# A change to a kernel

A Trainium2 kernel in raw Bass. Each change is traced through the code before it is run; then its result is given, and at the end why.

## The inputs

From the reference program:

~~~python
kernel_name = 'mk_audio_tower_d1_tok_audfeat1024_r4_ddba73'
~~~

The reference program's inputs, by name, type and shape:

~~~text
x: float32 [16, 256, 128]
L0_tok_W: float32 [256, 640]
L0_tok_b: float32 [256]
L0_tok_gamma: float32 [256]
L0_tok_beta: float32 [256]
L0_tok_running_mean: float32 [256]
L0_tok_running_var: float32 [256]
L0_attn_Wq: float32 [256, 256]
L0_attn_Wk: float32 [256, 256]
L0_attn_Wv: float32 [256, 256]
L0_attn_Wo: float32 [256, 256]
L0_attn_bo: float32 [256]
L0_attn_rel_emb: float32 [32, 16]
L0_ffn_w_gate: float32 [768, 256]
L0_ffn_w_up: float32 [768, 256]
L0_ffn_w_down: float32 [256, 768]
~~~

## The kernel

This version passes the check below. Parts that the changes do not touch are left out, as marked.

~~~python
import itertools
import math
from contextlib import ExitStack
import numpy as np
import concourse.bass as bass
from concourse import mybir
F32, F16, BF16 = mybir.dt.float32, mybir.dt.float16, mybir.dt.bfloat16
I16, U16, I32 = mybir.dt.int16, mybir.dt.uint16, mybir.dt.int32
ALU = mybir.AluOpType
ACT = mybir.ActivationFunctionType
X = mybir.AxisListType.X
ABSMAX = bass.bass_isa.ReduceOp.absmax
B, T, D = 16, 256, 128
CTX = 5
N = T - CTX + 1
TT = N // 2
C = 256
H, DH = 16, 16
KT = C // 128
NP = 256
G = 4
INNER, MT = 768, 6
BUCKETS, MAXDIST = 32, 128
LINE = TT - 1 + N
MASKED = -3.0e38
EPS = 1e-5
QMAX, WQMAX, BLOCK = 32767.0, 7.0, 32
FLOOR = 1e-12
CH, UW = 8, 3 * 2 * N
P1_ROWS, P2_ROWS = 65, 66
TWO_ONES = float(np.ones(2, np.float16).view(np.float32)[0])
W_CONV, W_Q, W_K, W_V, W_O, W_GATE, W_UP, W_DOWN = range(8)
def bucket_onehot():
    n = np.arange(-(TT - 1), N)
    large = BUCKETS // 2 + (np.log(np.maximum(n, 1) / (BUCKETS // 2)) / math.log(MAXDIST / (BUCKETS // 2))
                            * (BUCKETS - BUCKETS // 2)).astype(np.int64)
    bucket = np.where(n < BUCKETS // 2, n, np.minimum(large, BUCKETS - 1))
    hot = ((np.arange(BUCKETS)[:, None] == bucket[None, :]) & (n >= 0)[None, :]).astype(np.float32)
    return np.concatenate([hot, hot[:, ::-1]], axis=1)
def audio_tower(nc, x, cw, cb, gamma, beta, rmean, rvar, wq, wk, wv, wo, bo, rel, wg, wu, wd, hot, out):
    with ExitStack() as ctx:
        def sb(name, shape, dt=F32, scope=None):
            return (scope or ctx).enter_context(nc.sbuf_tensor(name, shape, dt))
        def sem(name):
            return ctx.enter_context(nc.semaphore(name))
        ps = ctx.enter_context(nc.psum_tensor("ps", [128, 8, 512], F32))
        line_t = nc.dram_tensor("line_t", (H, LINE), F32)
        line_n = nc.dram_tensor("line_n", (H, LINE), BF16)
        res = nc.dram_tensor("res", (B, TT, 2 * C), F32)
        up_raw = nc.dram_tensor("up_raw", (CH, 2, 128, UW), F32)
        identf = sb("identf", [128, 128])
        x2t = sb("x2t", [128, B, KT, N])
        wscale = sb("wscale", [128, 8])
        winv = sb("winv", [128, 8])
        wgT = sb("wgT", [128, 2, KT, INNER], F16)
        wuT = sb("wuT", [128, 2, KT, INNER], F16)
        wdT = sb("wdT", [128, 2, MT, C], F16)
        amax_x = sb("amax_x", [128, B])
        names = """nhalf_set w_loaded ff_in var_in rstd_out ffT_ps ff_hi ff_lo consts wamax wall wpow winv_s wdq_s wdq_i wdq_w wT_ps wT_hi wT_lo wabs lines_ps lines_sb
            lines_dram bias_in anti_r antib_r flipT_ps flipN_ps biasT_r biasN_r vec_ready cbx_r vec_in ident pool_init dve_init act_init
            x_in xT_ps xh_r xl_r conv_ps relu_r v1_r h_r hb_r bns_r mv_r ve_r rstd_r nb_r xn_r
            xnT_ps xnh_r xnl_r q_ps k_ps v_ps qh_r ql_r kh_r kl_r va_r stack_in
            p1_ps mx_r mT_ps mneg_r mneg_in p2_ps sb_r exp_r pv_ps osb_r oT_ps rc_r on_r onT_ps onh_r onl_r
            wo_ps h2_r spilled bns2_r mv2_r ve2_r rstd2_r nb2_r nm2_r nm_r xn2_r x2T_ps x2_r ax_r
            xi_r xqh_r xq_r ag_r ared par sc_r ap_r ao_r oq_r oh_r ol_r""".split()
        names += [n + str(i) for n in "g_ps g_r u_ps raw_r raw_out raw_in gq_r sig_r sq_r p_r au_r uq_r g2_r o_r".split()
                  for i in range(2)]
        names += [n + str(i) for n in "dn_ps h_in y_r y_out".split() for i in range(4)]
        S = {n: sem(n) for n in names}
        def wait(eng, name, count):
            if isinstance(count, int) and count <= 0:
                return
            eng.wait_ge(S[name], count)
        def from_zero(eng, end, body):
            body(0)
            with eng.Fori(1, end) as i:
                body(i)
        def unregistered(eng, b):
            if not isinstance(b, int):
                eng.wait_ge(S["ident"], 2)
        def valued(eng, count):
            return count if isinstance(count, int) else eng.compute_val(count)
        pa = ctx.enter_context(ExitStack())
        def sba(name, shape, dt=F32):
            return sb(name, shape, dt, pa)
        identb = sba("identb", [128, 128], BF16)
# ... lines 87 to 90 left out
        biasN = sba("biasN", [128, H, N], BF16)
# ... lines 92 to 97 left out
        va = [sba(f"va{i}", [128, 2, H, 32]) for i in range(2)]
        qh, ql, kh, kl = (sba(n, [128, 2, NP], F16) for n in ("qh", "ql", "kh", "kl"))
        mneg = sba("mneg", [H, NP], F16)
# ... lines 101 to 104 left out
        FF, NB = MT * C, MT * C // BLOCK
# ... lines 106 to 111 left out
        flipN = sb("flipN", [128, H, N], BF16, pw)
        anti = sb("anti", [128, TT], F32, pw)
        antib = sb("antib", [128, TT], BF16, pw)
# ... lines 115 to 127 left out
        rstd_line = nc.dram_tensor("rstd_line", (C,), F32)
        def bcast(v):
            return bass.AP(v.tensor, v.offset, [[0, 128], [1, C]])
        def ff_view(i):
            return ff_n[:, i, :].rearrange("p (m c) -> p m c", m=MT if i < 2 else 2)
# ... lines 133 to 144 left out
        banks = [blocks[i:i + 4] for i in range(0, len(blocks), 4)]
        ff_banks = [ff_blocks[i:i + 4] for i in range(0, len(ff_blocks), 4)]
        def bank_dst(group, part):
            n = len(group)
            _, w, k, m, _ = group[0]
            cols = w.shape[3]
            flat = w[:, part, :, :].rearrange("p k c -> p (k c)")
            at = k * cols + m * 128
            return flat[:, at:at + n * 128], n
        def heads(km, i):
            if i < 2:
                return sq_n[:, i, km // 2, :].rearrange("p (s m r) -> p m r s", s=8, m=2)[:, km % 2]
            return sq_n[:, i, km // 2, km % 2 * 128:km % 2 * 128 + 128]
        def square(w, part, km, i):
            cols = w[:, part, km // 2, km % 2 * 128:km % 2 * 128 + 128]
            return cols.rearrange("p (r s) -> p r s", s=8) if i < 2 else cols
        def power(dve, cols, nth):
            dve.wait_ge(S["wall"], nth)
            nc.vector.tensor_scalar(wal[:, cols], wal[:, cols], 1e-30, None, ALU.max).then_inc(S["wpow"], 1)
            dve.wait_ge(S["wpow"], 3 * nth - 2)
            nc.vector.tensor_scalar(wal[:, cols].bitcast(I32), wal[:, cols].bitcast(I32), 0x7F800000, None,
                                    ALU.bitwise_and).then_inc(S["wpow"], 1)
            dve.wait_ge(S["wpow"], 3 * nth - 1)
            nc.vector.tensor_scalar(wscale[:, cols], wal[:, cols], 1.0 / 64, None, ALU.mult).then_inc(S["wpow"], 1)
            dve.wait_ge(S["wpow"], 3 * nth)
            nc.vector.reciprocal(winv[:, cols], wscale[:, cols]).then_inc(S["winv_s"], 1)
        def bias_terms(pool):
            done = itertools.count(1)
            def step(ins):
                ins.then_inc(S["cbx_r"], 1)
                pool.wait_ge(S["cbx_r"], next(done))
# ... lines 176 to 184 left out
        CBX = 2 + 1 + 3 * 3 - 1
        with nc.Block() as block:
            @block.sync
            def _(sp):
                sp.dma_start(hot_s[:], hot).then_inc(S["consts"], 16)
                sp.dma_start(rel_s[:], rel).then_inc(S["consts"], 16)
                sp.dma_start(cw_n[:], cw.rearrange("(o p) k -> p o k", p=128)).then_inc(S["w_loaded"], 16)
                for i, w in enumerate(sq_dram):
                    sp.dma_start(sq_n[:, i], w.rearrange("(k p) c -> p k c", p=128)).then_inc(S["w_loaded"], 16)
                sp.wait_ge(S["lines_sb"], 4)
                sp.dma_start(line_t.ap(), lt_s[:]).then_inc(S["lines_dram"], 16)
                sp.dma_start(line_n.ap(), ln_s[:]).then_inc(S["lines_dram"], 16)
                sp.wait_ge(S["lines_dram"], 32)
                sp.dma_start(flipT[0:TT], bass.AP(line_t, 0, [[1, TT], [LINE, H], [1, N]])).then_inc(S["bias_in"], 16)
                sp.dma_start(flipN[0:TT], bass.AP(line_n, 0, [[1, TT], [LINE, H], [1, N]])).then_inc(S["bias_in"], 16)
# ... lines 200 to 226 left out
            def _(dve):
# ... lines 228 to 249 left out
                for t in (qh, ql, kh, kl):
                    nc.vector.memset(t[:, :, N:NP], 0.0).then_inc(S["dve_init"], 1)
                nc.vector.memset(mneg[:, N:NP], 0.0).then_inc(S["dve_init"], 1)
                dve.wait_ge(S["ident"], 2)
                nc.vector.tensor_copy(identb[:], identf[:]).then_inc(S["dve_init"], 1)
                dve.wait_ge(S["anti_r"], 2)
                nc.vector.tensor_copy(antib[:], anti[:]).then_inc(S["antib_r"], 1)
                power(dve, slice(0, 5), 1)
                dve.wait_ge(S["winv_s"], 1)
# ... lines 259 to 261 left out
                for j, group in enumerate(banks):
# ... lines 263 to 266 left out
                    nc.vector.scalar_tensor_tensor(lo, ps[:, 2 + j, 0:128 * n], winv[:, col:col + 1], hi,
                                                   ALU.mult, ALU.subtract).then_inc(S["wT_lo"], 1)
                for i, w in enumerate((wqT, wkT, wvT, woT)):
                    dve.wait_ge(S["wT_hi"], len(banks) + 4 * i + 4)
                    for km in range(2 * KT):
                        nc.vector.scalar_tensor_tensor(square(w, 1, km, i), heads(km, i), winv[:, 1 + i:2 + i],
                                                       square(w, 0, km, i), ALU.mult, ALU.subtract
                                                       ).then_inc(S["wT_lo"], 1)
                for i in range(H // 2):
                    dve.wait_ge(S["flipN_ps"], i + 1)
                    nc.vector.tensor_copy(biasN[0:TT, 2 * i:2 * i + 2].rearrange("p h n -> p (h n)"),
                                          ps[0:TT, i % 2, 0:2 * N]).then_inc(S["biasN_r"], 1)
            @block.scalar
            def _(act):
                act.dma_start(var[:], rvar.rearrange("(p k) -> p k", p=128)).then_inc(S["var_in"], 16)
                for i, v in enumerate(vec_dram):
                    dst = bc[:, i, :] if i < 4 else vec[:, i - 4, :]
                    act.dma_start(dst, bcast(v)).then_inc(S["vec_in"], 16)
                act.wait_ge(S["vec_ready"], 2)
                act.dma_start(rstd_line.ap().rearrange("(p k) -> p k", p=128), var[:]).then_inc(S["rstd_out"], 16)
# ... lines 287 to 299 left out
                for i in range(H // 2):
                    act.wait_ge(S["flipT_ps"], i + 1)
                    nc.scalar.activation(biasT[0:TT, 2 * i:2 * i + 2].rearrange("p h n -> p (h n)"),
                                         ps[0:TT, 6 + i % 2, 0:2 * N], ACT.Copy).then_inc(S["biasT_r"], 1)
            @block.tensor
            def _(pe):
                pe.wait_ge(S["consts"], 32)
                for i in range(2):
                    nc.tensor.matmul(ps[0:H, i, 0:LINE], rel_s[:], hot_s[:, i * LINE:(i + 1) * LINE],
                                     start=True, stop=True).then_inc(S["lines_ps"], 1)
                pe.wait_ge(S["ident"], 2)
                pe.wait_ge(S["w_loaded"], 80)
                for j, group in enumerate(banks):
                    for n, g in enumerate(group):
                        last = nc.tensor.transpose(ps[:, 2 + j, n * 128:(n + 1) * 128], g[0], identf[:])
                    last.then_inc(S["wT_ps"], 1)
                pe.wait_ge(S["bias_in"], 32)
                pe.wait_ge(S["antib_r"], 1)
                pe.wait_ge(S["lines_sb"], 4)
                for i in range(H // 2):
                    pair = slice(2 * i, 2 * i + 2)
                    if i >= 2:
                        pe.wait_ge(S["biasT_r"], i - 1)
                        pe.wait_ge(S["biasN_r"], i - 1)
                    nc.tensor.matmul(ps[0:TT, 6 + i % 2, 0:2 * N], anti[0:TT], flipT[0:TT, pair], start=True, stop=True
                                     ).then_inc(S["flipT_ps"], 1)
                    nc.tensor.matmul(ps[0:TT, i % 2, 0:2 * N], antib[0:TT], flipN[0:TT, pair], start=True, stop=True
                                     ).then_inc(S["flipN_ps"], 1)
        pw.close()
        xin = sba("xin", [128, 2, D])
        xh, xl = sba("xh", [128, T], F16), sba("xl", [128, T], F16)
        h = sba("h", [128, 2, C])
        hall = sba("hall", [128, B, 2 * C])
        bns, bns2 = sba("bns", [128, 2, 6]), sba("bns2", [128, 2, 6])
        mv, mv2 = sba("mv", [128, 2, 2]), sba("mv2", [128, 2, 2])
        ve, ve2 = sba("ve", [128, 2]), sba("ve2", [128, 2])
        rstd, rstd2 = sba("rstd", [128, 2]), sba("rstd2", [128, 2])
        nb, nb2 = sba("nb", [128, 2]), sba("nb2", [128, 2])
        xn, xn2 = sba("xn", [128, 2, C]), sba("xn2", [128, 2, C])
        xnh, xnl = sba("xnh", [128, KT, N], F16), sba("xnl", [128, KT, N], F16)
        mx = sba("mx", [128, 2, H])
        sbr = sba("sbr", [128, 4, 2 * N])
        pt = sba("pt", [128, 2, 3, 2 * N])
        osb = sba("osb", [128, G, N])
        rc = sba("rc", [128, 2, H])
        on = sba("on", [128, 2, C])
        onh, onl = sba("onh", [128, KT, N], F16), sba("onl", [128, KT, N], F16)
        OB, MB = 4, 6
        def pieces(kind, off, first, end):
            return [(kind, off, n) for n in range(first, end)]
        P2, P1 = pieces("P2", 0, 0, 12), pieces("P1", 1, 0, 12)
        PE_ORDER = [P2[0], ("k", 1, 0), ("k", 1, 1), P2[1], ("conv", 2, 0), ("PV", -1, 3), P2[2], P2[3],
                    ("conv", 2, 1), P2[4], ("conv", 2, 2), P2[5], ("OT0", -1, 0), ("conv", 2, 3), ("conv", 2, 4),
                    ("PV", 0, 0), P1[0], ("OT1", -1, 0), P1[1], ("conv", 2, 5), P1[2], P1[3],
                    ("onT", -1, 0), P1[4], ("v", 1, 0), P1[5], P1[6], ("wo", -1, 0), P1[7],
                    ("wo", -1, 1), P1[8], ("v", 1, 1), P1[9], P1[10], ("xT", 3, 0), P1[11], ("PV", 0, 1), ("xnT", 2, 0),
                    P2[6], P2[7], P2[8], ("mT", 1, 0), ("q", 2, 0), P2[9], ("x2T", -1, 0), P2[10], ("q", 2, 1),
                    P2[11], ("PV", 0, 2)]
        DVE_ORDER = [P2[0], P2[1], ("kl", 1), P2[2], P2[3], P2[4], P2[5], ("on", -1, 0), P1[0], ("on", -1, 1),
                     P1[1], P1[2], P1[3], P1[4], ("onl", -1), P1[5], P1[6],
                     ("stats", 2), P1[7], ("h2", -1), P1[8], P1[9], ("stats2", -1), P1[10], ("xl", 3), P1[11],
                     ("xnl", 2), P2[6], P2[7], P2[8], P2[9], P2[10], ("ql", 2), P2[11]]
        ACT_ORDER = [P2[0], ("kh", 1), P2[1], ("osb", -1, 3), P2[2], P2[3], P2[4], P2[5], ("osb", 0, 0),
                     ("relu", 2), ("onh", -1), ("xn", 2), ("va", 1), ("xh", 3), ("xnh", 2), ("osb", 0, 1), ("xn2", -1),
                     P2[6], ("mneg", 1), P2[7], P2[8], ("x2", -1), P2[9], ("qh", 2), P2[10], ("osb", 0, 2), P2[11]]
        FF_BANKS = len(ff_banks)
        FF_DVE = {(-2, ("stats", 2)): [("ffabs", 0), ("ffdq", 0, 0)],
                  (-2, ("xnl", 2)): [("ffdq", 0, 1)], (-1, ("kl", 1)): [("ffdq", 0, 2), ("ffpow", 0)]}
        FF_ACT = {(-1, ("relu", 2)): [("ffhi", 0, j) for j in range(6)],
                  (-1, ("xn", 2)): [("ffhi", 0, j) for j in range(6, FF_BANKS - 1)],
                  (-1, ("va", 1)): [("ffhi", 0, FF_BANKS - 1)]}
        for c in range(12):
            FF_DVE[B - 1, P2[c]] = [("ax", c - B + 1)]
        for c, at in zip(range(12, B), (("on", -1, 1), ("onl", -1), ("h2", -1), ("stats2", -1))):
            FF_DVE[B, at] = [("ax", c - B)]
        FF_PE = {(-1, P1[2]): [("ffT", 0, 0), ("ffT", 0, 1)]}
        for j in range(FF_BANKS):
            FF_DVE[-1, P1[j + 2]] = [("fflo", 0, j)]
            if j >= 2:
                FF_PE[-1, P1[j + 2]] = [("ffT", 0, j)]
        def step_order(order, ff, b):
            if not isinstance(b, int):
                return order
            todo = []
            for st in order:
                if runs(b, st[1]):
                    todo += [st] + ff.get((b, st), [])
            return todo
        MISC = [[("conv", "relu_r", 1, 1, 2), ("v", "va_r", 1, 1, 1), ("xnT", "xnl_r", 1, 1, 2),
# ... lines 389 to 394 left out
        PIECES = [st for st in PE_ORDER if st[0] in ("P1", "P2")]
        score_bank = {(kind, n): i % 4 for i, (kind, off, n) in enumerate(PIECES)}
        def runs(b, off):
            return not isinstance(b, int) or 0 <= b + off < B
        def misc_free(pe, stage, b):
            r, i = misc_at[stage]
            i -= 1
            for back in range(5):
                while i >= 0:
                    _, name, per, n, off = MISC[r][i]
                    if runs(b - back if isinstance(b, int) else b, off):
                        return wait(pe, name, per * (b - back + off) + n)
                    i -= 1
                i += len(MISC[r])
        def score_free(pe, st, b):
            i = PIECES.index(st) - 4
            for back in range(5):
                while i >= 0:
                    kind, off, n = PIECES[i]
                    if runs(b - back if isinstance(b, int) else b, off):
                        return wait(pe, "sb_r" if kind == "P2" else "mx_r", 12 * (b - back + off) + n + 1)
                    i -= 4
                i += len(PIECES)
        def piece_heads(n):
            g, j = n // 3, n % 3
            if j == 2:
                return range(4 * g, 4 * g + 4), TT
            return range(4 * g + 2 * j, 4 * g + 2 * j + 2), N
        def three(out_ap, pairs):
            todo = []
            for (ah, al), (bh, bl) in pairs:
                todo += [(ah, bh), (al, bh), (ah, bl)]
            for i, (a, w) in enumerate(todo):
                last = nc.tensor.matmul(out_ap, a, w, start=(i == 0), stop=(i == len(todo) - 1))
            return last
        def pe_step(pe, b, par):
            odd = 1 - par
            for st in step_order(PE_ORDER, FF_PE, b):
# ... lines 433 to 436 left out
                if name == "ffT":
                    wait(pe, "wdq_w", part // (FF_BANKS // 3) + 1)
                    wait(pe, "ff_lo", part - 1)
                    for n, g in enumerate(ff_banks[part]):
                        last = nc.tensor.transpose(ps[:, OB + part % 2, n * 128:(n + 1) * 128], g[0], identf[:])
                    last.then_inc(S["ffT_ps"], 1)
                elif name == "xT":
                    wait(pe, "x_in", 16 * (c + 1))
                    misc_free(pe, name, b)
                    nc.tensor.transpose(bank[:, 0:128], xin[:, 0], identf[:])
                    nc.tensor.transpose(bank[:, 128:256], xin[:, 1], identf[:]).then_inc(S["xT_ps"], 1)
                elif name == "conv":
                    if part == 0:
# ... lines 450 to 484 left out
                    todo += [(w[:, 1, k, cols], xnh[:, k]) for k in range(KT)]
                    for i, (a, v) in enumerate(todo):
                        last = nc.tensor.matmul(bank[:, part * N:(part + 1) * N], a, v, start=(i == 0),
                                                stop=(i == 5))
                    if part == 1:
                        last.then_inc(S[name + "_ps"], 1)
                elif name == "v":
                    if part == 0:
                        misc_free(pe, name, b)
                    rows = slice(part * TT, (part + 1) * TT)
                    last = three(bank[0:TT, part * C:(part + 1) * C],
                                 [((xnh[:, k, rows], xnl[:, k, rows]), (wvT[:, 0, k], wvT[:, 1, k]))
                                  for k in range(KT)])
                    if part == 1:
                        last.then_inc(S["v_ps"], 1)
                elif name == "P1":
                    if part == 0:
                        wait(pe, "stack_in", 96 * (c + 1))
                    score_free(pe, st, b)
                    heads, w = piece_heads(part)
                    qt = slice(0, TT) if w == TT else slice(TT, N)
                    dst = ps[0:TT, score_bank[name, part], 0:2 * N]
                    nc.tensor.matmul(dst, identb[0:TT, 0:TT], biasN[0:TT, heads[0]:heads[-1] + 1, N - w:N],
                                     start=True, stop=True)
                    for n, hd in enumerate(heads):
                        last = nc.tensor.matmul(dst[:, n * w:(n + 1) * w], qS[odd][0:P1_ROWS, hd, qt],
                                                kS[odd][0:P1_ROWS, hd, 0:w], start=False, stop=True,
                                                skip_group_check=True)
                    last.then_inc(S["p1_ps"], 1)
                elif name == "mT":
                    wait(pe, "mx_r", 12 * (c + 1))
                    misc_free(pe, name, b)
                    for t in range(2):
                        last = nc.tensor.matmul(bank[0:H, t * TT:(t + 1) * TT], mx[0:TT, t, :], identf[0:TT, 0:TT],
                                                start=True, stop=True)
                    last.then_inc(S["mT_ps"], 1)
                elif name == "P2":
                    if part == 0:
                        wait(pe, "mneg_in", 16 * (c + 1))
                    score_free(pe, st, b)
                    heads, w = piece_heads(part)
                    kt = slice(TT, N) if w == TT else slice(0, TT)
                    for n, hd in enumerate(heads):
                        last = nc.tensor.matmul(ps[0:TT, score_bank[name, part], n * w:(n + 1) * w],
                                                kS[par][0:P2_ROWS, hd, kt], qS[par][0:P2_ROWS, hd, N - w:N],
                                                start=True, stop=True)
                    last.then_inc(S["p2_ps"], 1)
                elif name == "PV":
                    g, vc = part, va[odd if off else par]
                    if isinstance(c, int) and c == 0:
                        wait(pe, "ff_lo", FF_BANKS)
                    wait(pe, "exp_r", 12 * c + 3 * (g + 1))
                    wait(pe, "va_r", c + 1)
                    wait(pe, "osb_r", 4 * c + g - 1)
                    p = pt[0:TT, g % 2]
                    for i in range(4):
                        nc.tensor.matmul(ps[32 * i:32 * i + 32, OB + g % 2, 0:N], vc[0:TT, 0, 4 * g + i, :],
                                         p[:, i // 2, (i % 2) * N:(i % 2) * N + N], start=True, stop=True,
                                         skip_group_check=True)
                    for i in range(4):
                        last = nc.tensor.matmul(ps[32 * i:32 * i + 32, OB + g % 2, TT:N],
                                                vc[0:TT, 1, 4 * g + i, :], p[:, 2, i * TT:(i + 1) * TT],
                                                start=False, stop=True, skip_group_check=True)
                    last.then_inc(S["pv_ps"], 1)
                elif name in ("OT0", "OT1"):
                    t = int(name[2])
                    wait(pe, "osb_r", 4 * (c + 1))
                    misc_free(pe, name, b)
                    for g in range(G):
                        last = nc.tensor.transpose(bank[0:TT, g * 128:(g + 1) * 128],
                                                   osb[:, g, t * TT:(t + 1) * TT], identf[:])
                    last.then_inc(S["oT_ps"], 1)
                elif name == "onT":
                    wait(pe, "on_r", 2 * (c + 1))
                    misc_free(pe, name, b)
                    for k in range(KT):
                        for t in range(2):
                            last = nc.tensor.transpose(bank[:, k * N + t * TT:k * N + (t + 1) * TT],
                                                       on[0:TT, t, k * 128:(k + 1) * 128], identf[0:TT, 0:TT])
                    last.then_inc(S["onT_ps"], 1)
                elif name == "wo":
                    if part == 0:
                        wait(pe, "onh_r", c + 1)
                        wait(pe, "onl_r", c + 1)
                        misc_free(pe, name, b)
                    rows = slice(part * TT, (part + 1) * TT)
# ... lines 571 to 583 left out
        def misc(stage):
            return ps[:, misc_bank[stage], :]
        def whole(ap):
            return ap[:].rearrange("p k n -> p (k n)")
        def hall_of(c):
            return hall[0:TT, c, :] if isinstance(c, int) else hall[0:TT, bass.ds(c, 1), :].rearrange("p a n -> p (a n)")
        def x2t_of(c):
            return x2t[:, c] if isinstance(c, int) else x2t[:, bass.ds(c, 1)].rearrange("p a k n -> p (a k) n")
        def dve_step(dve, b, par):
            for st in step_order(DVE_ORDER, FF_DVE, b):
                name, off = st[0], st[1]
                c = b + off
                if name == "ffabs":
                    dve.wait_ge(S["ff_in"], 48)
                    for i in range(3):
                        nc.vector.tensor_reduce(ff_s[:, i], ff_n[:, i].rearrange("p (a b) -> p a b", b=BLOCK), X,
                                                ALU.max, apply_absolute_value=True).then_inc(S["wabs"], 1)
                    for i in range(3):
                        dve.wait_ge(S["wabs"], i + 1)
# ... lines 603 to 627 left out
                elif name == "P2":
# ... lines 629 to 632 left out
                    nc.vector.tensor_tensor(sbr[0:TT, n % 4].rearrange("p (h w) -> p h w", w=w),
                                            ps[0:TT, score_bank[name, n], 0:2 * N].rearrange("p (h w) -> p h w", w=w),
                                            biasT[0:TT, heads[0]:heads[-1] + 1, 0:w], ALU.add).then_inc(S["sb_r"], 1)
                elif name == "P1":
                    n = st[2]
                    heads, w = piece_heads(n)
                    wait(dve, "p1_ps", 12 * c + n + 1)
                    if n == 0:
                        wait(dve, "mT_ps", c)
                    nc.vector.tensor_reduce(mx[0:TT, 0 if w == TT else 1, heads[0]:heads[-1] + 1],
                                            ps[0:TT, score_bank[name, n], 0:2 * N].rearrange("p (h w) -> p h w", w=w),
                                            X, ALU.max).then_inc(S["mx_r"], 1)
                elif name == "xl":
                    wait(dve, "xh_r", c + 1)
                    wait(dve, "conv_ps", c)
                    nc.vector.tensor_tensor(xl[:], misc("xT")[:, 0:T], xh[:], ALU.subtract).then_inc(S["xl_r"], 1)
                elif name in ("stats", "stats2"):
                    if name == "stats":
# ... lines 651 to 675 left out
                elif name == "on":
                    t = st[2]
                    src = misc(f"OT{t}")[0:TT].rearrange("p (h e) -> p h e", e=32)
                    wait(dve, "oT_ps", 2 * c + t + 1)
                    wait(dve, "onT_ps", c)
                    nc.vector.reciprocal(rc[0:TT, t], src[:, :, DH]).then_inc(S["rc_r"], 1)
                    wait(dve, "rc_r", 2 * c + t + 1)
                    nc.vector.tensor_tensor(on[0:TT, t].rearrange("p (h e) -> p h e", e=DH), src[:, :, 0:DH],
                                            rc[0:TT, t].unsqueeze(2).broadcast_to([TT, H, DH]), ALU.mult
                                            ).then_inc(S["on_r"], 1)
                elif name == "onl":
                    wait(dve, "onh_r", c + 1)
                    wait(dve, "wo_ps", c)
                    nc.vector.tensor_tensor(whole(onl), misc("onT")[:, 0:2 * N], whole(onh), ALU.subtract
                                            ).then_inc(S["onl_r"], 1)
                elif name == "h2":
                    wait(dve, "wo_ps", c + 1)
# ... lines 693 to 699 left out
                                            ).then_inc(S["ax_r"], 1)
        def act_step(act, b, par):
            odd = 1 - par
            for st in step_order(ACT_ORDER, FF_ACT, b):
                name, off = st[0], st[1]
                c = b + off
                if name == "ffhi":
                    group = ff_banks[st[2]]
                    act.wait_ge(S["winv_s"], 2)
                    act.wait_ge(S["ffT_ps"], st[2] + 1)
                    nc.scalar.activation(bank_dst(group, 0)[0], ps[:, OB + st[2] % 2, :], ACT.Copy,
                                         scale=winv[:, group[0][4]:group[0][4] + 1]).then_inc(S["ff_hi"], 1)
                elif name == "P2":
                    n = st[2]
                    wait(act, "sb_r", 12 * c + n + 1)
                    wait(act, "pv_ps", 4 * c + n // 3 - 1)
                    nc.scalar.activation(pt[0:TT, n // 3 % 2, n % 3], sbr[0:TT, n % 4], ACT.Exp
                                         ).then_inc(S["exp_r"], 1)
                elif name == "osb":
                    g = st[2]
                    wait(act, "pv_ps", 4 * c + g + 1)
                    if g == 0:
                        wait(act, "oT_ps", 2 * c)
                    nc.scalar.activation(osb[:, g], ps[:, OB + g % 2, 0:N], ACT.Copy).then_inc(S["osb_r"], 1)
                elif name == "xh":
                    wait(act, "xT_ps", c + 1)
                    wait(act, "conv_ps", c)
                    nc.scalar.activation(xh[:], misc("xT")[:, 0:T], ACT.Copy).then_inc(S["xh_r"], 1)
                elif name == "relu":
                    wait(act, "conv_ps", c + 1)
                    wait(act, "xn_r", 2 * c)
                    wait(act, "hb_r", c)
                    nc.scalar.activation(h[0:TT], misc("conv")[0:TT].rearrange("p (t c) -> p t c", t=2), ACT.Relu,
                                         scale=wscale[0:TT, 0:1]).then_inc(S["relu_r"], 1)
                elif name in ("xn", "xn2"):
                    if name == "xn":
                        src, dst, r, o, sfx, read = h, xn, rstd, nb, "", "xnT_ps"
# ... lines 737 to 741 left out
                    for t in range(2):
                        nc.scalar.activation(dst[0:TT, t], src[0:TT, t], ACT.Identity, bias=o[0:TT, t:t + 1],
                                             scale=r[0:TT, t:t + 1]).then_inc(S[f"xn{sfx}_r"], 1)
                elif name == "mneg":
                    wait(act, "mT_ps", c + 1)
                    wait(act, "mneg_in", 16 * c)
                    nc.scalar.activation(mneg[:, 0:N], misc("mT")[0:H, 0:N], ACT.Copy, scale=-1.0
                                         ).then_inc(S["mneg_r"], 1)
                elif name == "xnh":
                    wait(act, "xnT_ps", c + 1)
                    wait(act, "v_ps", c)
                    nc.scalar.activation(whole(xnh), misc("xnT")[:, 0:2 * N], ACT.Copy).then_inc(S["xnh_r"], 1)
                elif name in ("qh", "kh"):
                    hi, col = (qh, 0) if name == "qh" else (kh, 1)
                    wait(act, name[0] + "_ps", c + 1)
                    wait(act, "stack_in", 96 * c)
                    nc.scalar.activation(hi[:, :, 0:N], misc(name[0])[:, 0:2 * N].rearrange("p (m n) -> p m n", m=2),
                                         ACT.Copy, scale=qks[:, col:col + 1]).then_inc(S[name + "_r"], 1)
                elif name == "va":
                    wait(act, "v_ps", c + 1)
                    wait(act, "pv_ps", 4 * (c - 1))
                    nc.scalar.activation(va[odd][0:TT, :, :, 0:DH],
                                         misc("v")[0:TT].rearrange("p (t h e) -> p t h e", t=2, h=H), ACT.Copy,
                                         scale=wscale[0:TT, W_V:W_V + 1]).then_inc(S["va_r"], 1)
                elif name == "onh":
                    wait(act, "onT_ps", c + 1)
                    wait(act, "wo_ps", c)
                    nc.scalar.activation(whole(onh), misc("onT")[:, 0:2 * N], ACT.Copy).then_inc(S["onh_r"], 1)
                elif name == "x2":
                    wait(act, "x2T_ps", c + 1)
                    nc.scalar.activation(x2t_of(c), misc("x2T")[:, 0:2 * N].rearrange("p (k n) -> p k n", k=KT),
                                         ACT.Copy).then_inc(S["x2_r"], 1)
        def pool_norm(pool, c, m, v, r, o, sfx):
            wait(pool, f"mv{sfx}_r", 2 * (c + 1))
            wait(pool, f"xn{sfx}_r", 2 * c)
            nc.gpsimd.tensor_tensor(v[0:TT], m[0:TT, :, 1], epsc[0:TT], ALU.add).then_inc(S[f"ve{sfx}_r"], 1)
            nc.gpsimd.tensor_tensor(o[0:TT], m[0:TT, :, 0], minus[0:TT], ALU.mult).then_inc(S[f"nm{sfx}_r"], 1)
            wait(pool, f"ve{sfx}_r", c + 1)
            nc.gpsimd.tensor_tensor(r[0:TT], v[0:TT], nhalf[0:TT], ALU.pow).then_inc(S[f"rstd{sfx}_r"], 1)
            wait(pool, f"rstd{sfx}_r", c + 1)
            wait(pool, f"nm{sfx}_r", c + 1)
            nc.gpsimd.tensor_tensor(o[0:TT], o[0:TT], r[0:TT], ALU.mult).then_inc(S[f"nb{sfx}_r"], 1)
# ... lines 784 to 803 left out
        def load_x(sp, c):
            unregistered(sp, c)
            wait(sp, "xT_ps", c)
            src = x[c] if isinstance(c, int) else x[bass.ds(c, 1)].rearrange("a t d -> (a t) d")
            sp.dma_start(xin[:], src.rearrange("(a p) d -> p a d", p=128)).then_inc(S["x_in"], 16)
# ... lines 809 to 836 left out
        INIT = 2 + 2 + 2 + 4 + 1 + 1 + 2
        with nc.Block() as block:
            @block.tensor
            def _(pe):
                pe.wait_ge(S["dve_init"], INIT)
                for b in range(-3, 2):
                    pe_step(pe, b, b % 2)
                with pe.Fori(1, 6) as k:
                    for par in range(2):
                        pe_step(pe, 2 * k + par, par)
                for b in range(12, 17):
                    pe_step(pe, b, b % 2)
            @block.vector
            def _(dve):
                dve.wait_ge(S["dve_init"], INIT)
                for b in range(-3, 2):
                    dve_step(dve, b, b % 2)
                with dve.Fori(1, 6) as k:
                    for par in range(2):
                        dve_step(dve, 2 * k + par, par)
                for b in range(12, 17):
                    dve_step(dve, b, b % 2)
            @block.scalar
            def _(act):
                act.wait_ge(S["dve_init"], INIT)
                for b in range(-3, 2):
                    act_step(act, b, b % 2)
                with act.Fori(1, 6) as k:
                    for par in range(2):
                        act_step(act, 2 * k + par, par)
                for b in range(12, 17):
                    act_step(act, b, b % 2)
            @block.gpsimd
            def _(pool):
                for b in range(-3, 2):
                    pool_step(pool, b, b % 2)
                with pool.Fori(1, 6) as k:
                    for par in range(2):
                        pool_step(pool, 2 * k + par, par)
                for b in range(12, 17):
                    pool_step(pool, b, b % 2)
# ... lines 878 to 900 left out
        def small(dve, ins):
            done[0] += 1
            ins.then_inc(S["sc_r"], 1)
            dve.wait_ge(S["sc_r"], done[0])
        def least(dve, unit, to):
            small(dve, nc.vector.reciprocal(col["t"], col[unit]))
            small(dve, nc.vector.tensor_scalar(col[to], col["t"], FLOOR, None, ALU.mult))
        def step_of(dve, name, least_step, s, inv):
            small(dve, nc.vector.tensor_scalar(col[s], col[name], 1.0 / QMAX, least_step, ALU.mult, ALU.max))
            small(dve, nc.vector.reciprocal(col[inv], col[s]))
        def times(dve, to, a, b):
            small(dve, nc.vector.tensor_tensor(col[to], col[a], b, ALU.mult))
        def over_partitions(pool, n, src, dst):
            pool.wait_ge(S["ared"], n)
            nc.gpsimd.partition_all_reduce(col[dst], col[src], 128, ABSMAX).then_inc(S["par"], 1)
        def unit(u):
            return gat[:, bass.ds(u, 1), :].rearrange("p a n -> p (a n)")
        def amax_at(i, u):
            return amax[:, i, bass.ds(u, 1)]
        XC = 2 * KT * N
        xf = x2t[:].rearrange("p b k n -> p (b k n)")
        xq = xf.bitcast(F16)
        def product(w, c, hf):
            for j in range(3):
                m = slice((3 * hf + j) * 128, (3 * hf + j + 1) * 128)
                i = 0
                for wp, xp in ((0, 0), (0, 1), (1, 0)):
                    for k in range(KT):
                        rhs = xq[:, bass.ds(c * 2 * XC + xp * XC + k * 2 * N, 2 * N)]
                        last = nc.tensor.matmul(ps[:, 3 * hf + j, 0:2 * N], w[:, wp, k, m], rhs,
                                                start=(i == 0), stop=(i == 5))
                        i += 1
            return last
        def banks_of(hf):
            return ps[:, 3 * hf:3 * hf + 3, 0:2 * N]
        def three_rows(ap):
            return ap.rearrange("p (j n) -> p j n", j=3)
# ... lines 938 to 944 left out
        def turn(i):
            return CH - 1 if isinstance(i, int) else i - 1
# ... lines 947 to 953 left out
                def integers(c):
                    wait(dve, "xq_r", c)
                    nc.vector.tensor_scalar(xi[:].rearrange("p (k b n) -> p k b n", k=KT, b=2),
                                            x2t[:, bass.ds(2 * c, 2)].rearrange("p b k n -> p k b n"),
                                            col["inv_x"], None, ALU.mult).then_inc(S["xi_r"], 1)
                    wait(dve, "xqh_r", c + 1)
                    nc.vector.tensor_tensor(xq[:, bass.ds(c * 2 * XC + XC, XC)], xi[:],
                                            xq[:, bass.ds(c * 2 * XC, XC)], ALU.subtract).then_inc(S["xq_r"], 1)
                def largest(c):
                    for hf in range(2):
                        wait(dve, f"g_r{hf}", c + 1)
                        nc.vector.tensor_reduce(amax_at(0, 2 * c + hf), unit(2 * c + hf), X, ALU.max,
                                                apply_absolute_value=True).then_inc(S["ag_r"], 1)
# ... lines 967 to 971 left out
                def body(c):
                    integers(c + 1)
                    largest(c)
# ... lines 975 to 984 left out
                def body(c):
                    for hf in range(2):
                        wait(dve, f"raw_r{hf}", c + 1)
                        nc.vector.tensor_reduce(amax_at(1, 2 * c + hf), raw[hf][:], X, ALU.max,
                                                apply_absolute_value=True).then_inc(S[f"au_r{hf}"], 1)
                        wait(dve, f"sq_r{hf}", c + 1)
                        wait(dve, f"gq_r{hf}", c + 1)
                        nc.vector.scalar_tensor_tensor(unit(2 * c + hf), sq[hf][:], 65535.0, gq[hf][:], ALU.min,
                                                       ALU.mult).then_inc(S[f"p_r{hf}"], 1)
                        wait(dve, f"p_r{hf}", c + 1)
                        nc.vector.tensor_reduce(amax_at(2, 2 * c + hf), unit(2 * c + hf), X, ALU.max,
                                                apply_absolute_value=True).then_inc(S["ap_r"], 1)
# ... lines 997 to 1010 left out
                def body(i):
                    for hf in range(2):
                        wait(dve, f"uq_r{hf}", i + 1)
                        wait(dve, f"g2_r{hf}", i + 1)
                        nc.vector.tensor_tensor(unit(2 * turn(i) + hf), g2[hf][:], gq[hf][:], ALU.mult
                                                ).then_inc(S[f"o_r{hf}"], 1)
                    for hf in range(2):
                        wait(dve, f"o_r{hf}", i + 1)
                        nc.vector.tensor_reduce(amax_at(3, 2 * turn(i) + hf), unit(2 * turn(i) + hf), X, ALU.max,
                                                apply_absolute_value=True).then_inc(S["ao_r"], 1)
# ... lines 1021 to 1027 left out
                def body(c):
                    for hf in range(2):
                        wait(pe, "xq_r", c + 1)
                        wait(pe, f"g_r{hf}", c)
                        product(wgT, c, hf).then_inc(S[f"g_ps{hf}"], 1)
# ... lines 1033 to 1036 left out
                def body(c):
                    for hf in range(2):
                        wait(pe, f"raw_r{hf}", c)
                        product(wuT, c, hf).then_inc(S[f"u_ps{hf}"], 1)
# ... lines 1041 to 1044 left out
                def high(c):
                    wait(act, "xi_r", c + 1)
                    nc.scalar.activation(xq[:, bass.ds(c * 2 * XC, XC)], xi[:], ACT.Copy).then_inc(S["xqh_r"], 1)
                def keep(c):
                    for hf in range(2):
                        wait(act, f"g_ps{hf}", c + 1)
                        nc.scalar.activation(three_rows(unit(2 * c + hf)), banks_of(hf), ACT.Copy
                                             ).then_inc(S[f"g_r{hf}"], 1)
                high(0)
                def body(c):
                    high(c + 1)
                    keep(c)
# ... lines 1057 to 1075 left out
                def body(i):
                    for hf in range(2):
                        if isinstance(i, int) and hf == 0:
                            wait(act, "sc_r", scalars_at[3])
                        wait(act, f"o_r{hf}", i)
                        nc.scalar.activation(g2[hf][:], unit(2 * turn(i) + hf), ACT.Copy, scale=col["inv_p"]
                                             ).then_inc(S[f"g2_r{hf}"], 1)
# ... lines 1083 to 1087 left out
                def body(c):
                    for hf in range(2):
                        count = valued(pool, c + 1)
                        unregistered(pool, c)
                        wait(pool, f"sig_r{hf}", count)
                        wait(pool, f"p_r{hf}", c)
                        nc.gpsimd.tensor_scalar(sq[hf][:], sig[hf][:], 65536.0, 0.0, ALU.mult, ALU.add
                                                ).then_inc(S[f"sq_r{hf}"], 1)
# ... lines 1096 to 1098 left out
                def body(i):
                    for hf in range(2):
                        if not isinstance(i, int):
                            count = valued(pool, 16 * i)
                            unregistered(pool, i)
                            wait(pool, f"raw_in{hf}", count)
                        if isinstance(i, int) and hf == 0:
                            wait(pool, "sc_r", scalars_at[3])
                        wait(pool, f"o_r{hf}", i)
                        nc.gpsimd.tensor_scalar(gq[hf][:], raw[hf][:], col["inv_u"], 0.0, ALU.mult, ALU.add
                                                ).then_inc(S[f"uq_r{hf}"], 1)
# ... lines 1110 to 1113 left out
                def body(c):
                    for hf in range(2):
                        wait(sp, f"raw_r{hf}", c + 1)
                        sp.dma_start(up_raw.ap()[bass.ds(c, 1), hf].rearrange("a p n -> (a p) n"), raw[hf][:]
                                     ).then_inc(S[f"raw_out{hf}"], 16)
# ... lines 1119 to 1132 left out
        def flat(t, hf):
            return t[:, 3 * hf:3 * hf + 3].rearrange("p m n -> p (m n)")
# ... lines 1135 to 1137 left out
                def body(k):
                    for par in range(2):
                        c = 2 * k + par
                        wait(act, "ol_r", 2 * c)
                        for hf in range(2):
                            nc.scalar.activation(flat(oq, hf), unit(2 * c + hf), ACT.Copy, scale=col["inv_o"]
                                                 ).then_inc(S["oq_r"], 1)
                            wait(act, "oq_r", 2 * c + hf + 1)
                            if hf == 0:
                                for bb in range(2):
                                    wait(act, f"dn_ps{2 * par + bb}", k)
                            nc.scalar.activation(flat(oh[par], hf), flat(oq, hf), ACT.Copy).then_inc(S["oh_r"], 1)
# ... lines 1150 to 1152 left out
                def low(k, par):
                    c = 2 * k + par
                    for hf in range(2):
                        wait(dve, "oh_r", 2 * c + hf + 1)
                        if hf == 0:
                            for bb in range(2):
                                wait(dve, f"dn_ps{2 * par + bb}", k)
                        nc.vector.tensor_tensor(flat(ol[par], hf), flat(oq, hf), flat(oh[par], hf), ALU.subtract
                                                ).then_inc(S["ol_r"], 1)
                def finish(k, par):
                    for bb in range(2):
                        s = 2 * par + bb
                        wait(dve, f"dn_ps{s}", k + 1)
                        wait(dve, f"h_in{s}", 16 * (k + 1))
                        wait(dve, f"y_out{s}", 16 * k)
                        nc.vector.scalar_tensor_tensor(y[s][0:TT], ps[0:TT, s, :], col["size_y"][0:TT],
                                                       hin[s][0:TT], ALU.mult, ALU.add).then_inc(S[f"y_r{s}"], 1)
# ... lines 1170 to 1172 left out
                def body(k):
                    low(k, 1)
                    finish(k, 0)
                    low(k + 1, 0)
                    finish(k, 1)
# ... lines 1178 to 1202 left out
                def load(k, s):
                    sp.dma_start(hin[s][0:TT], res.ap()[bass.ds(4 * k + s, 1)].rearrange("a p n -> (a p) n")
                                 ).then_inc(S[f"h_in{s}"], 16)
                def store(k, s):
                    count = valued(sp, k + 1)
                    dst = out[bass.ds(4 * k + s, 1)].rearrange("a (t p) c -> p (a t) c", p=TT)
                    unregistered(sp, k)
                    wait(sp, f"y_r{s}", count)
                    sp.dma_start(dst, y[s][0:TT].rearrange("p (t c) -> p t c", t=2)).then_inc(S[f"y_out{s}"], 16)
                for s in range(4):
                    load(0, s)
                def body(k):
                    for s in range(4):
                        store(k, s)
                        load(k + 1, s)
# ... lines 1218 to 1222 left out
def kernel(x, L0_tok_W, L0_tok_b, L0_tok_gamma, L0_tok_beta, L0_tok_running_mean, L0_tok_running_var, L0_attn_Wq,
# ... lines 1224 to 1232 left out
    for name, a in given.items():
        arrays["in_" + name] = np.ascontiguousarray(a)
        args[name] = nc.dram_tensor("in_" + name, arrays["in_" + name].shape, F32, kind="ExternalInput").ap()
    out = nc.dram_tensor("out", (B, N, C), F32, kind="ExternalOutput").ap()
# ... lines 1237 to 1240 left out
~~~

## The check

Each version is built for the chip and then run in the instruction-level simulator with its race detector on. The run must end, and the outputs must be finite and agree with the reference within bounds. A version can fail by a data race, a semaphore race, a deadlock, NaN or inf, wrong values, a read of memory that it has not written, or a refusal by the build. The simulator fills memory that was never written with NaN and refuses most reads of bytes that still belong to an earlier tile.

## Change 1, to the kernel above

~~~diff
--- before.py
+++ after.py
@@ -60,7 +60,7 @@
             lines_dram bias_in anti_r antib_r flipT_ps flipN_ps biasT_r biasN_r vec_ready cbx_r vec_in ident pool_init dve_init act_init
             x_in xT_ps xh_r xl_r conv_ps relu_r v1_r h_r hb_r bns_r mv_r ve_r rstd_r nb_r xn_r
             xnT_ps xnh_r xnl_r q_ps k_ps v_ps qh_r ql_r kh_r kl_r va_r stack_in
-            p1_ps mx_r mT_ps mneg_r mneg_in p2_ps sb_r exp_r pv_ps osb_r oT_ps rc_r on_r onT_ps onh_r onl_r
+            marked seed_r p1_ps mx_r mT_ps mneg_r mneg_in p2_ps sb_r exp_r pv_ps osb_r oT_ps rc_r on_r onT_ps onh_r onl_r
             wo_ps h2_r spilled bns2_r mv2_r ve2_r rstd2_r nb2_r nm2_r nm_r xn2_r x2T_ps x2_r ax_r
             xi_r xqh_r xq_r ag_r ared par sc_r ap_r ao_r oq_r oh_r ol_r""".split()
         names += [n + str(i) for n in "g_ps g_r u_ps raw_r raw_out raw_in gq_r sig_r sq_r p_r au_r uq_r g2_r o_r".split()
@@ -325,6 +325,11 @@
                                      ).then_inc(S["flipT_ps"], 1)
                     nc.tensor.matmul(ps[0:TT, i % 2, 0:2 * N], antib[0:TT], flipN[0:TT, pair], start=True, stop=True
                                      ).then_inc(S["flipN_ps"], 1)
+                for i in range(4):
+                    pe.wait_ge(S["biasN_r"], H // 2)
+                    pe.wait_ge(S["wT_lo"], len(banks))
+                    nc.tensor.matmul(ps[0:TT, i, 0:2 * N], antib[0:TT], flipN[0:TT, 0:2], start=True, stop=True
+                                     ).then_inc(S["marked"], 1)
         pw.close()
         xin = sba("xin", [128, 2, D])
         xh, xl = sba("xh", [128, T], F16), sba("xl", [128, T], F16)
@@ -359,15 +364,17 @@
                      P1[1], P1[2], P1[3], P1[4], ("onl", -1), P1[5], P1[6],
                      ("stats", 2), P1[7], ("h2", -1), P1[8], P1[9], ("stats2", -1), P1[10], ("xl", 3), P1[11],
                      ("xnl", 2), P2[6], P2[7], P2[8], P2[9], P2[10], ("ql", 2), P2[11]]
-        ACT_ORDER = [P2[0], ("kh", 1), P2[1], ("osb", -1, 3), P2[2], P2[3], P2[4], P2[5], ("osb", 0, 0),
-                     ("relu", 2), ("onh", -1), ("xn", 2), ("va", 1), ("xh", 3), ("xnh", 2), ("osb", 0, 1), ("xn2", -1),
-                     P2[6], ("mneg", 1), P2[7], P2[8], ("x2", -1), P2[9], ("qh", 2), P2[10], ("osb", 0, 2), P2[11]]
+        SEED = pieces("seed", 1, 0, 12)
+        ACT_ORDER = [P2[0], ("kh", 1), P2[1], ("osb", -1, 3), P2[2], SEED[0], P2[3], SEED[1], P2[4], SEED[2], P2[5],
+                     SEED[3], ("osb", 0, 0), SEED[4], SEED[5], ("relu", 2), SEED[6], ("onh", -1), SEED[7], SEED[8],
+                     ("xn", 2), SEED[9], ("va", 1), SEED[10], ("xh", 3), SEED[11], ("xnh", 2), ("osb", 0, 1),
+                     ("xn2", -1), P2[6], ("mneg", 1), P2[7], P2[8], ("x2", -1), P2[9], ("qh", 2), P2[10],
+                     ("osb", 0, 2), P2[11]]
         FF_BANKS = len(ff_banks)
         FF_DVE = {(-2, ("stats", 2)): [("ffabs", 0), ("ffdq", 0, 0)],
                   (-2, ("xnl", 2)): [("ffdq", 0, 1)], (-1, ("kl", 1)): [("ffdq", 0, 2), ("ffpow", 0)]}
-        FF_ACT = {(-1, ("relu", 2)): [("ffhi", 0, j) for j in range(6)],
-                  (-1, ("xn", 2)): [("ffhi", 0, j) for j in range(6, FF_BANKS - 1)],
-                  (-1, ("va", 1)): [("ffhi", 0, FF_BANKS - 1)]}
+        FF_ACT = {(-1, SEED[j + 4]): [("ffhi", 0, j)] for j in range(7)}
+        FF_ACT[-1, SEED[11]] = [("ffhi", 0, j) for j in range(7, FF_BANKS)]
         for c in range(12):
             FF_DVE[B - 1, P2[c]] = [("ax", c - B + 1)]
         for c, at in zip(range(12, B), (("on", -1, 1), ("onl", -1), ("h2", -1), ("stats2", -1))):
@@ -500,12 +507,10 @@
                 elif name == "P1":
                     if part == 0:
                         wait(pe, "stack_in", 96 * (c + 1))
-                    score_free(pe, st, b)
+                    wait(pe, "seed_r", 12 * c + part + 1)
                     heads, w = piece_heads(part)
                     qt = slice(0, TT) if w == TT else slice(TT, N)
                     dst = ps[0:TT, score_bank[name, part], 0:2 * N]
-                    nc.tensor.matmul(dst, identb[0:TT, 0:TT], biasN[0:TT, heads[0]:heads[-1] + 1, N - w:N],
-                                     start=True, stop=True)
                     for n, hd in enumerate(heads):
                         last = nc.tensor.matmul(dst[:, n * w:(n + 1) * w], qS[odd][0:P1_ROWS, hd, qt],
                                                 kS[odd][0:P1_ROWS, hd, 0:w], start=False, stop=True,
@@ -527,7 +532,7 @@
                     for n, hd in enumerate(heads):
                         last = nc.tensor.matmul(ps[0:TT, score_bank[name, part], n * w:(n + 1) * w],
                                                 kS[par][0:P2_ROWS, hd, kt], qS[par][0:P2_ROWS, hd, N - w:N],
-                                                start=True, stop=True)
+                                                start=(n == 0), stop=True, skip_group_check=True)
                     last.then_inc(S["p2_ps"], 1)
                 elif name == "PV":
                     g, vc = part, va[odd if off else par]
@@ -715,6 +720,16 @@
                     wait(act, "pv_ps", 4 * c + n // 3 - 1)
                     nc.scalar.activation(pt[0:TT, n // 3 % 2, n % 3], sbr[0:TT, n % 4], ACT.Exp
                                          ).then_inc(S["exp_r"], 1)
+                elif name == "seed":
+                    n = st[2]
+                    if isinstance(c, int) and c == 0 and n == 0:
+                        wait(act, "biasN_r", H // 2)
+                        wait(act, "marked", 4)
+                    score_free(act, ("P1", off, n), b)
+                    heads, w = piece_heads(n)
+                    nc.scalar.activation(ps[0:TT, score_bank["P1", n], 0:2 * N].rearrange("p (h w) -> p h w", w=w),
+                                         biasN[0:TT, heads[0]:heads[-1] + 1, N - w:N], ACT.Copy
+                                         ).then_inc(S["seed_r"], 1)
                 elif name == "osb":
                     g = st[2]
                     wait(act, "pv_ps", 4 * c + g + 1)
~~~

### Trace

**Step 1. Hunks in order.**
- Names: semaphores `marked` and `seed_r` are added.
- First block, PE: four extra matmuls `ps[0:TT, i, 0:2 * N]`, i = 0..3, from `antib` and `flipN`, incrementing `marked`.
- `ACT_ORDER` gains `SEED[0..11]` at offset 1. `FF_ACT` is re-keyed to seeds.
- PE `P1`: `score_free` becomes a `seed_r` wait, and the identity-by-bias matmul goes.
- PE `P2`: `start=(n == 0)` with `skip_group_check=True`.
- ACT `seed`: copies bf16 `biasN` into score banks 0..3 and increments `seed_r`.

**Step 2. Bank map.** The score pieces in `PE_ORDER` are P2[0..5] (index 0..5), P1[0..11] (6..17) and P2[6..11] (18..23). With `i % 4`, P1[0..3] take banks 2, 3, 0, 1, and so on. Since 24 is a multiple of 4, the map repeats each trip. `PV` and `ffT` use `OB + ...`, which is 4 and 5. The `misc_bank` definition is left out; `OB, MB = 4, 6` indicates 6 and 7.

**Step 3. Are the written bits set when P1 adds with `start=False`?** The PSUM page of the Trainium skill says that engine writes leave the bits alone, and that a matmul without the first flag adds where the bit is set and overwrites where it is clear. The seed therefore needs bits on columns 0..503 of partitions 0..125.
- After a P2 piece with w=252: head 0 clears the bank's bits and sets 0..251. Head 1 finds 252..503 clear, overwrites and sets them. All 504 are set, and the P2 values are right.
- With w=126: four matmuls, where the first clears and the next three set 126..503. All 504 are set. Under the old `start=True` on each head, only the last head's columns would have stayed set; the P2 hunk closes that.
- After a P1 piece no clear occurs, so the bits stay set.
- First use, b=-1 (c=0): no P2 has run. The `marked` matmuls wrote 0:504 with `start=True` in banks 0..3, all on partitions 0:126.

P1[0] therefore adds onto its seed, and so do a middle trip and the last one (b=14, c=15).

**Step 4. Are the marking matmuls clear of other users?** Banks 0 and 1 are read by the DVE `biasN` copies, eight in all; `pe.wait_ge(S["biasN_r"], H // 2)` is 8. Banks 2 and up hold the weight transposes; the DVE `wT_lo` op reads the bank and takes `hi`, the ACT result, as an operand. Waiting for `wT_lo >= len(banks)` covers those banks, because the group increments precede the `square` ones in the DVE loop. The line matmuls in banks 0 and 1 were covered earlier by `lines_sb` 4. Inputs: `antib_r` and `bias_in` 32 were waited on above, and the operand shapes match the loop's pair 0.

**Step 5. Can memory freed by `pw.close()` be overwritten while a marking matmul reads `flipN`?** The new tensors may overlay it, and `load_x` on SP shows no `marked` wait. The end of the `nc.Block()` must supply this order. The old kernel leans on the same edge. The Trainium skill does not say what a block end does. ACT also waits `marked` 4 before the first seed, so the PSUM side is ordered explicitly; the SBUF side rests on the block edge and stays a small doubt.

**Step 6. Seed operands and values.** ACT reads bf16 SBUF `[126, heads, w]` and writes fp32 PSUM in the same shape, which the PSUM page allows at 4 bytes. The widths are 2×252 or 4×126, 504 elements inside one bank. bf16 to fp32 is exact, as the identity product was. The slice `N - w:N` is the removed matmul's slice. `biasN` comes from `sba`, so it outlives `pw`.

**Step 7. Bank hand-over.** `score_free(act, ("P1", off, n), b)` finds index 6+n and goes back four. Seed 0 waits `sb_r` for P2[2], and seed 3 for P2[5]. Seed 4 waits `mx_r` for P1[0], and seed 11 for P1[7]. Each reader waited for its matmuls, so PE to DVE to ACT is a chain. P1 waits `seed_r` 12c+part+1: 1 for c=0 part 0, 192 for c=15 part 11. Twelve seeds per c run in order on one engine. P2 keeps its own `score_free`. No two engines meet in a bank. Both new semaphores have one incrementing engine.

**Step 8. Does a seed sit behind an ACT step that needs a later P1? Steady trip:**
- `osb(0,0)` needs PV(0,0), before P1[0] on PE.
- Seed 5 needs DVE P1[1], behind `on(-1,1)`, which needs OT1, after P1[0].
- `relu(2)` precedes seed 6 and needs conv part 5, after P1[1].
- `onh` precedes seed 7 and needs onT, after P1[3].
- `xn(2)` precedes seed 9 and needs DVE `stats(2)`, after P1[6]; seeds 0..8 are out, and `onl` has `onh_r`.
- `va(1)` precedes seed 10 and needs v part 1, after P1[8]: seeded.
- `xh(3)` precedes seed 11 and needs xT, after P1[10]: seeded.
- `xnh` follows seed 11 and needs xnT, after P1[11].

The pool order inside `pool_step` is left out. If it normalised stats2 before stats, `xn` would hang, but nothing printed suggests that.

**Step 9. Trip b=-1 with the feed-forward weights.** There are 36 blocks, nine banks, by the shapes; the list is partly left out. PE runs ffT0 and ffT1 after P1[2], then ffT j after P1[j+2]. ACT runs ffhi j after seed j+4 for j=0..6, then ffhi 7 and 8 after seed 11.
- ffhi0 needs ffT0, after P1[2]: seeded.
- ffhi2 follows seed 6 and needs ffT2 after P1[4]; that waits `ff_lo` 1, from ffhi0.
- ffhi4, before `xn`, needs ffT4 after P1[6] and `ff_lo` 3, from ffhi2. DVE then reaches `stats(2)` behind fflo4.
- ffhi5 needs ffT5 after P1[7] and `ff_lo` 4, from ffhi3.
- `va` needs v part 1, behind ffT6, which waits `ff_lo` 5, that is fflo4: done.

Does `xh(3)` close a cycle, since ffhi7 comes after it? xT is behind ffT8, which waits `ff_lo` 7, meaning fflo0..6. fflo6 needs ffhi6, which precedes `xh`. Seed 11 then needs DVE P1[7], which precedes fflo5. DVE waits at fflo7 until ffhi7; ACT reaches it. No cycle.

**Step 10. Edges.** At b=15 the seeds and P1 both drop out through `runs`; P2[6] falls back past the P1 indices to P2[2]. At b=-1 seeds 0..3 find no predecessor and go ahead after `marked`. In `Fori` the counts are expressions like the neighbouring ones.

**Step 11. Weighing.** No fault was found. The riskiest new access is the P1 addition onto an ACT-written seed; `start=(n == 0)` in P2 and the four `marked` matmuls close it. Remaining doubts are the block edge over `flipN` and the unseen pool order. The forecast is a pass.

Verdict before the run: it passes the check (chance of passing: 84 in 100).

### Result

The version passed the check.

## Why change 1 passed

A near version deadlocked:

~~~text
DeadlockException: Deadlock detected!
simulate(): machine quiescent with 12 timeline(s) still parked — deadlock:
  Core 0: ACT waits for PE, PE waits for ACT.
  The program has branches, so an instruction said to be still to come may never run.
  Core 0: ACT is stuck at I-3795 (Activation, kernel.py:716): ffT_ps (Sem105) is 4 and must be >= 5. PE I-503 (Matmult, kernel.py:449) would add 1, but comes 6 instructions after I-496, where PE is stuck; 4 more instructions would add to it.
[cut]
~~~

From that version to this one:

~~~diff
--- before.py
+++ after.py
@@ -374,7 +374,6 @@
         FF_DVE = {(-2, ("stats", 2)): [("ffabs", 0), ("ffdq", 0, 0)],
                   (-2, ("xnl", 2)): [("ffdq", 0, 1)], (-1, ("kl", 1)): [("ffdq", 0, 2), ("ffpow", 0)]}
-        FF_ACT = {(-1, ("relu", 2)): [("ffhi", 0, j) for j in range(6)],
-                  (-1, ("xn", 2)): [("ffhi", 0, j) for j in range(6, FF_BANKS - 1)],
-                  (-1, ("va", 1)): [("ffhi", 0, FF_BANKS - 1)]}
+        FF_ACT = {(-1, SEED[j + 4]): [("ffhi", 0, j)] for j in range(7)}
+        FF_ACT[-1, SEED[11]] = [("ffhi", 0, j) for j in range(7, FF_BANKS)]
         for c in range(12):
             FF_DVE[B - 1, P2[c]] = [("ax", c - B + 1)]
~~~

In this version P1 on PE cannot start until ACT has seeded its bank: `wait(pe, "seed_r", 12 * c + part + 1)`. ACT therefore must never wait, ahead of a seed, for something PE issues after the P1 needing it. The tightest trip is b=-1, where PE places ffT0 and ffT1 after P1[2] and each later ffT j after P1[j+2], and ACT also runs the `ffhi` steps. `FF_ACT = {(-1, SEED[j + 4]): [("ffhi", 0, j)] for j in range(7)}` puts ffhi j behind seed j+4, at least two seeds beyond the P1 piece that precedes its transposes. The last two follow SEED[11].

The near version ran ffhi 0 to 5 after `("relu", 2)`, ahead of SEED[6]. ffhi4 needs `ffT_ps` 5, from ffT4 after P1[6]; P1[6] needs `seed_r` 7, which SEED[6] gives. The message shows ACT at `ffT_ps` 4 of 5 and PE stuck before I-503, likely at P1[6]. The count fits: ffT0 and ffT1 follow P1[2], ffT2 follows P1[4] and ffT3 follows P1[5]. The rule comes from the code's waits and in-order queues.

Values hold because an engine write leaves the written bits alone (PSUM page). The `marked` matmuls and `start=(n == 0)` leave bits set over all 504 columns, so P1 adds onto each seed.

The trace in hindsight. The forecast was right. Step 9 decided it: it walked ffhi, ffT and the seeds through b=-1 and found each P1 seeded before its transposes were needed. Its nine banks, partly from left-out lines, agree with the message: 4 arrived, 1 from I-503, 4 more. Step 8 left the order inside `pool_step` open, and the completed run settles it. Step 5 left the block edge over `flipN` open; the pass shows no race in the simulator and settles nothing about the chip.

To carry over. When a producer step moves to another engine's in-order list, check each wait ahead of it there, including the extra steps spliced in for one special trip, against what the consumer engine issues only after the moved step's result.
